# Hybrid stack of attention layers and routed-expert feed-forward layers

A Trainium2 kernel in raw Bass, and a series of changes to it. Each change is traced through the code, then its result is given.

The kernel keeps 2048 tokens of width 128 in `X` as 16 tiles and runs an opening attention layer, then the three entries of `LAYERS`. Five engine programs run side by side, ordered only by counting semaphores; at a phase boundary `phase_end` drains each engine and makes it wait for the others. In the pre-phases PE writes projections into eight PSUM banks, which ACT and DVE evacuate; `b_pre_pe`, `b_pre_act` and `b_pre_dve` pipeline eight groups of two tiles through the banks in `QKB` and `VB` and the `TOK` buffers inside `PR`. The `core_` functions then run softmax attention, with three batches in different stages at once. In the FFN layers `ffn_post_pool` scatters token rows by expert, 23 blocks of 128 rows pass through the expert matmuls, and the results are gathered back into `X`.

## The inputs

The reference program's inputs, by name, type and shape:

~~~text
L0_attn_a_x: float32 [8, 256, 128]
L0_attn_a_Qw: float32 [128, 128]
L0_attn_a_Kw: float32 [128, 128]
L0_attn_a_Vw: float32 [128, 128]
L0_attn_b_W_DQ: float32 [64, 8]
L0_attn_b_W_UQ: float32 [8, 64]
L0_attn_b_W_DKV: float32 [128, 8]
L0_attn_b_W_UKV: float32 [16, 128]
L0_attn_b_W_QR: float32 [64, 8]
L0_attn_b_W_KR: float32 [64, 8]
L0_attn_b_W_O: float32 [8, 8]
L0_attn_b_q_norm_w: float32 [8]
L0_attn_b_k_norm_w: float32 [8]
L0_ffn_ln1_g: float32 [128]
L0_ffn_ln1_b: float32 [128]
L0_ffn_ln2_g: float32 [128]
L0_ffn_ln2_b: float32 [128]
L0_ffn_wq: float32 [128, 128]
L0_ffn_bq: float32 [128]
L0_ffn_wk: float32 [128, 128]
L0_ffn_bk: float32 [128]
L0_ffn_wv: float32 [128, 128]
L0_ffn_bv: float32 [128]
L0_ffn_wo: float32 [128, 128]
L0_ffn_bo: float32 [128]
L0_ffn_gate_w: float32 [128, 8]
L0_ffn_gate_b: float32 [8]
L0_ffn_w1: float32 [8, 128, 512]
L0_ffn_b1: float32 [8, 512]
L0_ffn_w2: float32 [8, 512, 128]
L0_ffn_b2: float32 [8, 128]
~~~

## The kernel

This version passes the check below. Parts that the changes do not touch are left out, as marked.

~~~python
from contextlib import ExitStack
import concourse.bass as bass
from concourse import mybir
F32 = mybir.dt.float32
BF16 = mybir.dt.bfloat16
I32 = mybir.dt.int32
ALU = mybir.AluOpType
ACT = mybir.ActivationFunctionType
AX_X = mybir.AxisListType.X
P = 128
B, S = 8, 256
T = B * S
NT = T // P
CH = 512
NC = T // CH
H, DH = 16, 8
E, F = 8, 512
FC = F // P
NR = NT + E - 1
ROWS = 9 * DH
AUG = ROWS + 2
ROW = P + 1
SLOTS = 3
SLOT = H * S
LN_EPS = 1e-5
RMS_EPS = 1.1920929e-07
NEG = -1e30
HEAD_SCALE = DH ** -0.5
PB = P * S
QPARTS = 5
def at_least(eng, sem, count):
    if isinstance(count, int) and count <= 0:
        return
    eng.wait_ge(sem, count)
def hybrid_block_kernel(nc, a, out):
    ctx = ExitStack()
    with ctx:
        ctx.enter_context(nc.allow_non_contiguous_dma("small weights are laid out on load"))
        def sb(name, shape, dt=F32):
            return ctx.enter_context(nc.sbuf_tensor(name, shape, dt))
        def sems(prefix, names):
            each = {n: ctx.enter_context(nc.semaphore(prefix + "_" + n)) for n in names.split()}
            return each
        q_parts = nc.dram_tensor("q_parts", (B, QPARTS, P * S), BF16, kind="Internal")
        k_parts = nc.dram_tensor("k_parts", (B, 3, P * S), BF16, kind="Internal")
        routed_x = [nc.dram_tensor(f"routed_x{i}", (NR * P, ROW), F32, kind="Internal") for i in range(2)]
        moe_out = nc.dram_tensor("moe_out", (T + NR * P, P), F32, kind="Internal")
        X = sb("X", [P, T])
        HAT = sb("HAT", [P, NT * ROW])
        U = sb("U", [P, T])
        V = sb("V", [P, T])
        XT = sb("XT", [P, T])
        QP = sb("QP", [P, 3 * T], BF16)
        KP = sb("KP", [P, 3 * T], BF16)
        QS = sb("QS", [P, SLOTS * SLOT], BF16)
        KS = sb("KS", [P, SLOTS * SLOT], BF16)
        VP = sb("VP", [P, 2 * H * 32])
        PR = sb("PR", [P, 8 * CH])
        OT = sb("OT", [P, S])
        RC = sb("RC", [P, S])
        RES = sb("RES", [P, 2 * CH])
        MN = sb("MN", [P, 2 * 2 * 8])
        MHI = sb("MHI", [8, 2 * S], BF16)
        MLO = sb("MLO", [8, 2 * S], BF16)
# ... lines 65 to 69 left out
        WN = RES[:, 0:2 * P]
        WQ, WK, WV, WO = (sb(n, [P, P]) for n in ("WQ", "WK", "WV", "WO"))
        GW = sb("GW", [P, E])
        GBR = sb("GBR", [P, E])
        BVR = sb("BVR", [P, P])
        BOR = sb("BOR", [P, P])
        COLS = sb("COLS", [P, 8])
        BQ, BK, G1, BE1, G2, BE2, QNW, KNW = (COLS[:, i:i + 1] for i in range(8))
        EPS = sb("EPS", [P, 2])
        TABLE = sb("TABLE", [P, 1])
        BDQK = sb("BDQK", [P, 2 * P])
        BDQ, BDK = BDQK[:, 0:P], BDQK[:, P:2 * P]
        BDG, BDV, BDO = (sb(n, [P, P]) for n in ("BDG", "BDV", "BDO"))
        SMALL = sb("SMALL", [P, 64])
        IDF = sb("IDF", [P, P])
        IDB = sb("IDB", [P, P], BF16)
        MSK = sb("MSK", [P, 2 * P], BF16)
        MSKT = sb("MSKT", [P, P], BF16)
        TRI = sb("TRI", [P, P], BF16)
        ONB = sb("ONB", [P, P], BF16)
        SELN = [sb(f"SELN{g}", [P, P]) for g in range(2)]
        SELD = [sb(f"SELD{g}", [P, P]) for g in range(2)]
        BLK = sb("BLK", [P, P])
        BLKP = sb("BLKP", [P, P])
        REV = sb("REV", [P, E])
        J128 = sb("J128", [P, NT])
        I24 = sb("I24", [P, NR])
        ST = sb("ST", [P, NT * 6])
        tok = {n: sb("t_" + n, [P, NT]) for n in ("a", "b", "mean", "var", "std", "rstd", "c", "rt", "nm", "rs")}
        R = {n: RES[:, i * P:(i + 1) * P] for i, n in enumerate(("lg", "eq", "hot", "cnt", "s0", "s1", "slot"))}
        HOTB = sb("HOTB", [P, NT * E], BF16)
        RT_ = {n: sb("r_" + n, [P, E]) for n in ("n", "m0", "m1", "base")}
        TOP = sb("TOP", [P, NT])
        SLF = sb("SLF", [P, NT])
        SLOTI = sb("SLOTI", [P, NT], I32)
        CMP = RC[:, 0:NR * E]
        EXF = sb("EXF", [P, NR])
        EXI = sb("EXI", [P, NR], I32)
        IDS = sb("IDS", [P, NR], I32)
        bank = [ctx.enter_context(nc.psum_tensor(f"bank{i}", [P, CH], F32)) for i in range(8)]
        QT = QS[:, 0:2 * T].bitcast(F32)
        KT = QS[:, 2 * T:4 * T].bitcast(F32)
        PA = PR[:, 0:2 * S]
        PT = PR[:, 2 * S:4 * S]
        SQ, TOK = ([PR[:, o + i * CH:o + (i + 1) * CH] for i in range(n)] for o, n in ((0, 2), (2 * CH, 3)))
        MS, SD, INV = ([PR[:, 7 * CH + o + i * 64:7 * CH + o + (i + 1) * 64] for i in range(2)] for o in (0, P, 2 * P))
        KW, KK = PR[:, 5 * CH:6 * CH], PR[:, 6 * CH:7 * CH]
        TWS = V
        XS = [PR[:, i * ROW:(i + 1) * ROW] for i in range(4)]
        XST, YS, W1S, MIDT = ([PR[:, 4 * ROW + o + i * w:4 * ROW + o + (i + 1) * w] for i in range(n)]
                              for o, w, n in ((0, P, 2), (2 * P, P, 4), (6 * P, F, 2), (14 * P, F, 2)))
        FILL = QP[:, 0:2 * NR * ROW].bitcast(F32)
        GATH = XT
        RAW = [RES[:, g * S:(g + 1) * S] for g in range(2)]
        ld = sems("ld", "x wa wb ffn blk small moe zero")
# ... lines 125 to 139 left out
        FFN, ATTN_B = "ffn", "attention b"
        LAYERS = (FFN, ATTN_B, FFN)
        EARLY = 12
        s_out = ctx.enter_context(nc.semaphore("s_out"))
        counts = {"dve": 0, "act": 0}
        def dve_then(dve, ins):
            counts["dve"] += 1
            ins.then_inc(step["dve"], 1)
            dve.wait_ge(step["dve"], counts["dve"])
        def phase_end(eng, own, k):
            eng.drain().then_inc(own, 1)
            for other in (ph["pe"], ph["act"], ph["dve"], ph["pool"], ph["sp"]):
                if other is not own:
                    eng.wait_ge(other, k)
        def clear(eng, phase):
            for sem in phase.values():
                eng.sem_clear(sem)
        def tile_(buf, t, n=1):
            return buf[:, t * P:(t + n) * P]
        def hat_(t):
            return HAT[:, t * ROW:t * ROW + P]
        def stats(dve, src, t):
            return dve.bn_stats(ST[:, 6 * t:6 * t + 6], tile_(src, t))
        def part(buf, c, i):
            return buf[:, 6 * c * S:6 * (c + 1) * S].rearrange("p (b i s) -> p b i s", i=3, s=S)[:, :, i, :]
        def halves(x):
            return x.rearrange("p (b s) -> p b s", s=S)
        def ln_dve(dve, s, src, twice, first=0):
            for t in range(first, NT):
                last = stats(dve, src, t)
            if first < NT:
                dve_then(dve, last)
            st = ST[:, :].rearrange("p (t k) -> p t k", k=6)
            me, ve, mo, vo = (st[:, :, i] for i in (1, 2, 4, 5))
            ta, tb, mean, var = (tok[n][:, :] for n in ("a", "b", "mean", "var"))
            dve.tensor_tensor(ta, me, mo, ALU.subtract)
            dve.tensor_tensor(tb, ve, vo, ALU.add)
            dve_then(dve, dve.tensor_tensor(mean, me, mo, ALU.add))
            dve.tensor_scalar(mean, mean, 0.5, None, ALU.mult)
            dve_then(dve, dve.tensor_tensor(ta, ta, ta, ALU.mult))
            dve_then(dve, dve.scalar_tensor_tensor(out=var, in0=ta, scalar=float(P // 4), in1=tb,
                                                   op0=ALU.mult, op1=ALU.add))
            dve.tensor_scalar(var, var, 1.0 / P, None, ALU.mult).then_inc(s["var"], 1)
            dve.wait_ge(s["std"], 1)
            rstd = tok["rstd"][:, :]
            dve_then(dve, dve.reciprocal(rstd, tok["std"][:, :]))
            scale = rstd
            if twice:
                dve_then(dve, dve.tensor_tensor(ta, var, rstd, ALU.mult))
                dve.tensor_tensor(ta, ta, rstd, ALU.mult).then_inc(s["var2"], 1)
                dve.wait_ge(s["std2"], 1)
                dve_then(dve, dve.reciprocal(tb, tok["c"][:, :]))
                scale = tok["rt"][:, :]
                dve_then(dve, dve.tensor_tensor(scale, tb, rstd, ALU.mult))
            for t in range(NT):
                dve.tensor_scalar(hat_(t), tile_(src, t), mean[:, t:t + 1], scale[:, t:t + 1],
                                  ALU.subtract, ALU.mult).then_inc(s["hat"], 1)
        def ln_act(act, s, twice):
            act.activation(TABLE[:, :], EPS[:, 0:1], ACT.Sqrt)
            act.wait_ge(s["var"], 1)
            act.activation(tok["std"][:, :], tok["var"][:, :], ACT.Sqrt, bias=EPS[:, 0:1]).then_inc(s["std"], 1)
            if twice:
                act.wait_ge(s["var2"], 1)
                act.activation(tok["c"][:, :], tok["a"][:, :], ACT.Sqrt, bias=EPS[:, 0:1]).then_inc(s["std2"], 1)
        def transpose_pe(pe, s):
            for c in range(NC):
                pe.wait_ge(s["hat"], 4 * c + 4)
                for i in range(4):
                    last = pe.transpose(bank[c][:, i * P:(i + 1) * P], hat_(4 * c + i), IDF[:, :])
                last.then_inc(s["xt_ps"], 1)
        def transpose_act(act, s, gain=None, bias=None):
            for c in range(NC):
                act.wait_ge(s["xt_ps"], c + 1)
                dst = XT[:, c * CH:(c + 1) * CH]
                if gain is None:
                    act.activation(dst, bank[c][:, :], ACT.Copy).then_inc(s["xt"], 1)
                else:
                    act.activation(dst, bank[c][:, :], ACT.Identity, scale=gain, bias=bias).then_inc(s["xt"], 1)
        def attn_a_pe(pe):
            s = pa
            transpose_pe(pe, s)
            for c in range(NC):
# ... lines 222 to 230 left out
                for i in range(4):
                    last = pe.matmul(bank[c][:, i * P:(i + 1) * P], tile_(XT, 4 * c + i), wa["Vw"][:, :],
                                     start=True, stop=True)
                last.then_inc(s["v_ps"], 1)
            pe.wait_ge(s["q_ev"], NC)
            pe.wait_ge(s["k_ev"], NC)
            pe.wait_ge(s["v_ev"], NC)
            for step_ in range(NT + 2):
                t = step_
# ... lines 240 to 262 left out
        def attn_a_act(act):
# ... lines 264 to 267 left out
            for c in range(NC):
                act.wait_ge(s["q_ps"], c + 1)
                act.activation(QT[:, c * CH:(c + 1) * CH], bank[4 + c % 2][:, :], ACT.Copy).then_inc(s["q_ev"], 1)
                act.wait_ge(s["v_ps"], c + 1)
                act.activation(V[:, c * CH:(c + 1) * CH], bank[c][:, :], ACT.Copy).then_inc(s["v_ev"], 1)
            act.activation(TABLE[:, :], EPS[:, 0:1], ACT.Exp)
            for t in range(NT + 1):
# ... lines 275 to 312 left out
        def slot_of(b):
            return (b % SLOTS) * SLOT
        def core_pe(pe, s, causal, wout):
# ... lines 316 to 348 left out
            def maxima(b, u):
                pe.wait_ge(s["maxed"], 16 * b + 8 * u + 8)
                at_least(pe, s["m_lo"], 2 * b + u)
                for qt in range(2):
                    last = pe.transpose(bank[5][0:8, u * S + qt * P:u * S + (qt + 1) * P],
                                        MN[:, u * 16 + qt * 8:u * 16 + qt * 8 + 8], IDF[:, :])
                last.then_inc(s["m_t"], 1)
# ... lines 356 to 372 left out
            def select(b, k):
                g = k % 2
                if k == 0:
                    pe.wait_ge(s["raw0"], b + 1)
                    at_least(pe, s["added"], b)
                if k == 1:
                    pe.wait_ge(s["raw1"], b + 1)
                o = (1 - k // 2) * S
                last = pe.matmul(bank[6][:, o:o + S], (SELD, SELN)[k // 2][g][:, :], RAW[g],
                                 start=(g == 0), stop=(g == 1))
                if k == 3:
                    last.then_inc(s["selected"], 1)
            def project(b):
                pe.wait_ge(s["normed"], b + 1)
                for i in range(2):
                    last = pe.matmul(bank[6][:, i * P:(i + 1) * P], OT[:, i * P:(i + 1) * P], wout[:, :],
                                     start=True, stop=True)
                last.then_inc(s["projected"], 1)
            def batch(b, now, before, last_):
                for n in range(H):
                    if now:
                        scores(b, n)
                    if before:
                        shifted(b - 1, n)
                    q, odd = n // 4, n % 2
                    if odd and q == 0 and last_:
                        values(b - 2, 3, n // 2)
                    if odd and q > 0 and before:
                        values(b - 1, q - 1, n // 2 % 2)
                    if n == 1 and before:
                        maxima(b - 1, 1)
                    if n == 9 and now:
                        maxima(b, 0)
                    if n in (6, 7, 8) and last_:
                        select(b - 2, n - 6)
                    if n == 8 and last_:
                        select(b - 2, 3)
                    if n == 14 and last_:
                        project(b - 2)
            pe.wait_ge(s_pre["q_done"], 2 * NC)
            pe.wait_ge(s_pre["v_ev"], NC)
            batch(0, True, False, False)
            batch(1, True, True, False)
            with pe.Fori(2, B) as b:
                batch(b, True, True, True)
            batch(B, False, True, True)
            batch(B + 1, False, False, True)
        def core_act(act, s, causal):
            def exps(b, n):
                act.wait_ge(s["st"], 16 * b + n + 1)
                if n % 4 == 0:
                    at_least(act, s["pv"], 4 * b + n // 4 - 1)
                w = CH - P if causal else CH
                act.activation(PR[:, (n % 8) * CH:(n % 8) * CH + w], bank[2 + n % 2][:, 0:w], ACT.Exp,
                               scale=HEAD_SCALE).then_inc(s["exped"], 1)
            def high(b, u):
                act.wait_ge(s["m_t"], 2 * b + u + 1)
                at_least(act, s["shift1"] if u else s["shift0"], 32 * b)
                act.activation(MHI[:, u * S:(u + 1) * S], bank[5][0:8, u * S:(u + 1) * S], ACT.Copy)\
                    .then_inc(s["m_hi"], 1)
            def raw(b, g):
                act.wait_ge(s["pv"], 4 * b + 2 * g + 2)
                at_least(act, s["selected"], b)
                act.activation(RAW[g], bank[7 if g else 4][:, 0:S], ACT.Copy).then_inc(s["raw1" if g else "raw0"], 1)
            def batch(b, now, before, last_):
                for n in range(H):
                    if before:
                        exps(b - 1, n)
                    if n == 2 and before:
                        high(b - 1, 1)
                    if n == 4 and last_:
                        raw(b - 2, 1)
                    if n == 10 and now:
                        high(b, 0)
                    if n == 13 and before:
                        raw(b - 1, 0)
# ... lines 449 to 455 left out
        def core_dve(dve, s, acc):
# ... lines 457 to 464 left out
            def low(b, u):
                dve.wait_ge(s["m_hi"], 2 * b + u + 1)
                at_least(dve, s["shift1"] if u else s["shift0"], 32 * b)
                dve.tensor_tensor(MLO[:, u * S:(u + 1) * S], bank[5][0:8, u * S:(u + 1) * S],
                                  MHI[:, u * S:(u + 1) * S], ALU.subtract).then_inc(s["m_lo"], 1)
            def invert(b, i):
                dve.wait_ge(s["selected"], b + 1)
                dve.reciprocal(RC[:, i * P:(i + 1) * P], bank[6][:, S + i * P:S + (i + 1) * P]).then_inc(s["inverted"], 1)
            def divide(b):
                dve.wait_ge(s["inverted"], 2 * b + 2)
                at_least(dve, s["projected"], b)
                dve.tensor_tensor(OT[:, :], bank[6][:, 0:S], RC[:, :], ALU.mult).then_inc(s["normed"], 1)
            def add(b):
                dve.wait_ge(s["projected"], b + 1)
                d = acc[:, bass.ds(b * S, S)]
                dve.tensor_tensor(d, d, bank[6][:, 0:S], ALU.add).then_inc(s["added"], 1)
            def batch(b, now, before, last_):
                for n in range(H):
                    if now:
                        maximum(b, n)
                    if n == 3 and before:
                        low(b - 1, 1)
                    if n == 4 and not now and before:
                        dve.wait_ge(s["added"], EARLY // 2)
                        for t in range(EARLY):
                            stats(dve, acc, t)
                    if n in (9, 10) and last_:
                        invert(b - 2, n - 9)
                    if n == 11 and now:
                        low(b, 0)
                    if n == 12 and last_:
                        divide(b - 2)
                    if n == 15 and last_:
                        add(b - 2)
            batch(0, True, False, False)
            batch(1, True, True, False)
            if acc is U:
                dve.wait_ge(s_pre["u0"], NT + 1)
            with dve.Fori(2, B) as b:
                batch(b, True, True, True)
# ... lines 505 to 520 left out
        def core_sp(sp, s, parts):
            def store_parts(c):
                sp.wait_ge(s_pre["q_done"], 2 * (c + 1))
                sp.dma_start(bass.AP(k_parts, 6 * c * PB, [[S, P], [PB, 6], [1, S]]),
                             KP[:, 6 * c * S:6 * (c + 1) * S].rearrange("p (x s) -> p x s", s=S)).then_inc(parts[c], 16)
                for b in (2 * c, 2 * c + 1):
                    for first, n in ((0, 3), (3, 2)):
                        sp.dma_start(bass.AP(q_parts, (QPARTS * b + first) * PB, [[S, P], [PB, n], [1, S]]),
                                     QP[:, 3 * b * S:(3 * b + n) * S].rearrange("p (i s) -> p i s", s=S))\
                            .then_inc(parts[c], 16)
            def load(b):
# ... lines 532 to 534 left out
                for i in range(3):
                    rows = slice(3 * DH * i, 3 * DH * (i + 1))
                    sp.dma_start(QS[rows, o:o + SLOT],
                                 bass.AP(q_parts, (QPARTS * b + i) * PB, [[SLOT, 3 * DH], [1, SLOT]])).then_inc(sem, 16)
                    sp.dma_start(KS[rows, o:o + SLOT],
                                 bass.AP(k_parts, 3 * b * PB, [[SLOT, 3 * DH], [1, SLOT]])).then_inc(sem, 16)
            def ready(b):
                sp.wait_ge((s["qk_in0"], s["qk_in1"])[b % 2], 96 * (b // 2 + 1))
                sp.sem_inc(s["qk_ready"], 1)
            def shift(b, u):
                sp.wait_ge(s["m_lo"], 2 * b + u + 1)
                o = slot_of(b) + u * 8 * S
                for row, m in ((ROWS, MHI), (ROWS + 1, MLO)):
                    sp.dma_start(QS[row:row + 1, o:o + 8 * S].rearrange("o (n t) -> o n t", t=S),
                                 m[:, u * S:(u + 1) * S]).then_inc(s["shift1"] if u else s["shift0"], 16)
# ... lines 550 to 565 left out
        def second_part(act, s, c, i):
            act.wait_ge(s["r2"], 2 * c + i + 1)
            act.activation(part((QP, KP)[i], c, 1), halves(RES[:, i * CH:(i + 1) * CH]), ACT.Copy).then_inc(s["ka"], 1)
        def third_parts(pool, s):
            for c in range(NC):
                for i, buf in enumerate((QP, KP)):
                    pool.wait_ge(s["ka"], 2 * c + i + 1)
                    pool.tensor_tensor(part(buf, c, 2), halves(RES[:, i * CH:(i + 1) * CH]), part(buf, c, 1),
                                       ALU.subtract).then_inc(s["q_done"], 1)
        def ffn_pre_pe(pe, s):
            transpose_pe(pe, s)
            for c in range(NC):
# ... lines 578 to 582 left out
                for i in range(4):
                    last = pe.matmul(bank[c][:, i * P:(i + 1) * P], tile_(XT, 4 * c + i), WV[:, :],
                                     start=True, stop=True)
                last.then_inc(s["v_ps"], 1)
        def ffn_pre_act(act, s):
            ln_act(act, s, True)
            transpose_act(act, s, G1, BE1)
            for c in range(NC):
                for i, (sem, bk, bias, buf) in enumerate(((s["q_ps"], 4, BQ, QP), (s["k_ps"], 6, BK, KP))):
                    act.wait_ge(sem, c + 1)
                    act.activation(part(buf, c, 0), halves(bank[bk + c % 2][:, :]), ACT.Identity, bias=bias)\
                        .then_inc(s["qa"], 1)
                for i in range(2):
                    second_part(act, s, c, i)
        def ffn_pre_dve(dve, s, first):
            ln_dve(dve, s, X, True, first)
            for c in range(NC):
                for i, (bk, bias, buf) in enumerate(((4, BQ, QP), (6, BK, KP))):
                    dve.wait_ge(s["qa"], 2 * c + i + 1)
                    at_least(dve, s["q_done"], 2 * (c - 1) + i + 1)
                    dve.scalar_tensor_tensor(out=halves(RES[:, i * CH:(i + 1) * CH]), in0=halves(bank[bk + c % 2][:, :]),
                                             scalar=bias, in1=part(buf, c, 0), op0=ALU.add, op1=ALU.subtract)\
                        .then_inc(s["r2"], 1)
                dve.wait_ge(s["v_ps"], c + 1)
                dve.tensor_tensor(V[:, c * CH:(c + 1) * CH].rearrange("p (t n) -> p t n", n=P),
                                  bank[c][:, :].rearrange("p (t n) -> p t n", n=P),
                                  BVR[:, :].rearrange("p (o n) -> p o n", o=1).to_broadcast([P, 4, P]), ALU.add)\
                    .then_inc(s["v_ev"], 1)
        def inner_residual(pool, s):
            for t in range(NT):
                pool.wait_ge(s["hat"], t + 1)
                pool.tensor_scalar(tile_(U, t), hat_(t), tok["c"][:, t:t + 1], None, ALU.mult)\
                    .then_inc(s["u0"], 1)
            pool.wait_ge(s["u0"], NT)
            u = U[:, :].rearrange("p (t n) -> p t n", n=P)
            pool.tensor_tensor(u, u, BOR[:, :].rearrange("p (o n) -> p o n", o=1).to_broadcast([P, NT, P]), ALU.add)\
                .then_inc(s["u0"], 1)
        def expert_reg(eng, i):
            return eng.value_load(EXI[0:1, i:i + 1], min_val=0, max_val=E - 1)
        def ffn_post_pe(pe, s, first_layer):
            v = dict(hat=s["v_hat"], xt_ps=s["v_xt_ps"])
            transpose_pe(pe, v)
            for t in range(NT):
                if t % 4 == 0:
                    pe.wait_ge(s["v_xt"], t // 4 + 1)
                last = pe.matmul(bank[4][:, t * E:(t + 1) * E], tile_(XT, t), GW[:, :], start=True, stop=True)
            last.then_inc(s["logits"], 1)
            pe.wait_ge(s["hot"], 1)
            pe.matmul(bank[5][:, 0:P], TRI[:, :], HOTB[:, :], start=True, stop=True)
            pe.matmul(bank[5][:, P:2 * P], ONB[:, :], HOTB[:, :], start=True, stop=True).then_inc(s["prefix"], 1)
            pe.wait_ge(s["experts"], 1)
            if first_layer:
                b_small_pe(pe)
                pe.wait_ge(prep["blocks"], 1)
            xs = (s["xs0"], s["xs1"], s["xs2"], s["xs3"])
            for k in range(NR + 2):
                i = k
                if i < NR:
                    pe.wait_ge(xs[i % 4], 16 * (i // 4 + 1))
                    at_least(pe, s["x_tb"], i - 1)
                    pe.transpose(bank[i % 2][:, 0:P], XS[i % 4][:, 0:P], IDF[:, :]).then_inc(s["x_t"], 1)
                i = k - 1
                if 0 <= i < NR:
                    pe.wait_ge(s["x_tb"], i + 1)
                    pe.wait_ge(s["w1"], i + 1)
                    at_least(pe, s["mid"], i - 1)
                    for c in range(FC):
                        last = pe.matmul(bank[2 + i % 2][:, c * P:(c + 1) * P], W1S[i % 2][:, c * P:(c + 1) * P],
                                         XST[i % 2], start=True, stop=True)
                    last.then_inc(s["up"], 1)
                i = k - 2
                if 0 <= i < NR:
                    e = expert_reg(pe, i)
                    pe.wait_ge(s["relu"], i + 1)
                    at_least(pe, s["y"], i - 1)
                    for c in range(FC):
                        last = pe.matmul(bank[6 + i % 2][:, 0:P], MIDT[i % 2][:, c * P:(c + 1) * P],
                                         W2[:, bass.ds(e * F + c * P, P)], start=(c == 0), stop=(c == FC - 1))
                    last.then_inc(s["down"], 1)
        def ffn_post_act(act, s):
            ln_act(act, dict(var=s["v_var"], std=s["v_std"]), False)
            transpose_act(act, dict(xt_ps=s["v_xt_ps"], xt=s["v_xt"]), G2, BE2)
            for k in range(NR + 1):
# ... lines 666 to 671 left out
                if i >= 0:
                    act.wait_ge(s["mid"], i + 1)
                    act.activation(MIDT[i % 2], MIDT[i % 2], ACT.Relu).then_inc(s["relu"], 1)
        def ffn_post_dve(dve, s, rows, first_layer, last_layer):
            ln_dve(dve, dict(var=s["v_var"], std=s["v_std"], hat=s["v_hat"]), U, False, EARLY)
            dve.wait_ge(s["logits"], 1)
            def te(buf):
                return buf.rearrange("p (t e) -> p t e", e=E)
            def over_t(row):
                return row.rearrange("p (o e) -> p o e", o=1).to_broadcast([P, NT, E])
            def over_e(col):
                return col.rearrange("p (t o) -> p t o", o=1).to_broadcast([P, NT, E])
# ... lines 684 to 729 left out
            def first_weights(i):
                at_least(dve, s["up"], i - 1)
                dve.tensor_copy(W1S[i % 2], W1[:, bass.ds(expert[i] * F, F)]).then_inc(s["w1"], 1)
            first_weights(0)
            first_weights(1)
            for k in range(1, NR + 2):
                i = k - 1
                if i < NR:
# ... lines 738 to 740 left out
                    dve.tensor_tensor(MIDT[i % 2].rearrange("p (c t) -> p c t", t=P),
                                      bank[2 + i % 2][:, :].rearrange("p (c t) -> p c t", t=P),
                                      bias.to_broadcast([P, FC, P]), ALU.add).then_inc(s["mid"], 1)
                    dve.tensor_copy(IDS[:, i:i + 1], XS[i % 4][:, P:ROW].bitcast(I32)).then_inc(s["ids"], 1)
                i = k + 1
# ... lines 746 to 754 left out
            for c in range(NC):
                c4 = slice(c * CH, (c + 1) * CH)
                dve.tensor_tensor(X[:, c4], X[:, c4], U[:, c4], ALU.add).then_inc(s["xu"], 1)
            dve.wait_ge(s["xu"], NC)
            for c in range(NC):
                c4 = slice(c * CH, (c + 1) * CH)
                dve.wait_ge(s[f"back{c}"], 16)
                dve.tensor_tensor(X[:, c4], X[:, c4], GATH[:, c4], ALU.add).then_inc(s["done"], 1)
                if not last_layer:
                    dve.wait_ge(s["done"], c + 1)
                    for t in range(4 * c, 4 * c + 4):
                        stats(dve, X, t)
        def rows_of(t):
            return bass.IndirectOffsetOnAxis(SLOTI[:, t:t + 1], 0)
        def ffn_post_pool(pool, s, rows, rx):
            pool.wait_ge(s["slots"], 1)
            for t in range(NT):
                pool.indirect_dma_start(bass.AP(rx, 0, [[ROW, NR * P], [1, ROW]]), rows_of(t),
                                        HAT[:, t * ROW:(t + 1) * ROW], None).then_inc(rows["scattered"], 16)
            for i in range(NR):
                pool.wait_ge(s["ids"], i + 1)
                pool.wait_ge(s["y"], i + 1)
                pool.indirect_dma_start(bass.AP(moe_out, 0, [[P, T + NR * P], [1, P]]),
                                        bass.IndirectOffsetOnAxis(IDS[:, i:i + 1], 0), YS[i % 4], None)\
                    .then_inc(rows[f"out{i % 4}"], 16)
        def ffn_post_sp(sp, s, rows, rx, last_layer):
            xs = (s["xs0"], s["xs1"], s["xs2"], s["xs3"])
            sp.wait_ge(rows["scattered"], 16 * NT)
            for i in range(NR):
                at_least(sp, s["x_t"], i - 3)
                at_least(sp, s["ids"], i - 3)
                sp.dma_start(XS[i % 4], bass.AP(rx, i * P * ROW, [[ROW, P], [1, ROW]])).then_inc(xs[i % 4], 16)
            for i in range(4):
                sp.wait_ge(rows[f"out{i}"], 16 * ((NR - 1 - i) // 4 + 1))
            for c in range(NC):
                sp.dma_start(GATH[:, c * CH:(c + 1) * CH].rearrange("p (t c) -> p t c", c=P),
                             bass.AP(moe_out, c * CH * P, [[P, P], [P * P, CH // P], [1, P]])).then_inc(s[f"back{c}"], 16)
            if last_layer:
                for c in range(NC):
                    sp.wait_ge(s["done"], c + 1)
                    sp.dma_start(bass.AP(out.tensor, c * CH * P, [[P, P], [P * P, CH // P], [1, P]]),
                                 X[:, c * CH:(c + 1) * CH].rearrange("p (t c) -> p t c", c=P)).then_inc(s_out, 16)
                sp.wait_ge(s_out, 16 * NC)
        def b_small_pe(pe):
            pe.wait_ge(prep["repeated"], 1)
            pe.matmul(bank[7][:, 0:P], TWS[0:64, 0:P], TWS[0:64, P:2 * P], start=True, stop=True)
            pe.matmul(bank[7][:, P:2 * P], TWS[:, 2 * P:3 * P], TWS[:, 3 * P:4 * P], start=True, stop=True)
            pe.matmul(bank[7][:, 2 * P:3 * P], TWS[0:64, 4 * P:5 * P], TWS[0:64, 5 * P:6 * P], start=True, stop=True)
            pe.matmul(bank[7][:, 3 * P:4 * P], TWS[:, 2 * P:3 * P], TWS[:, 6 * P:7 * P], start=True, stop=True)\
                .then_inc(prep["product"], 1)
        GROUPS = NT // 2
        QKB, VB = (7, 0, 3), (1, 2)
        def b_pre_pe(pe, s):
            transpose_pe(pe, s)
            for step_ in range(GROUPS + 3):
                g = step_
                c = g // 2
                if g < GROUPS:
                    pe.wait_ge(s["xt"], 2 if c == 0 else NC)
                    at_least(pe, s["scaled"], g - 2)
                    for i in range(2):
                        last = pe.matmul(bank[QKB[g % 3]][:, i * S:(i + 1) * S], tile_(XT, 2 * g + i), BDQK[:, :],
                                         start=True, stop=True)
                    last.then_inc(s["qk_ps"], 1)
                    if g % 2 == 0:
                        at_least(pe, s["v_ev"], c - 1)
                    for i in range(2):
                        o = (2 * (g % 2) + i) * P
                        last = pe.matmul(bank[VB[c % 2]][:, o:o + P], tile_(XT, 2 * g + i), BDV[:, :],
                                         start=True, stop=True)
                    if g % 2:
                        last.then_inc(s["v_ps"], 1)
                g = step_ - 3
                c = g // 2
                if g >= 0:
                    pe.wait_ge(s["scaled"], g + 1)
                    if g % 2 == 0:
                        at_least(pe, s["r2"], 2 * c - 1)
                        at_least(pe, s["kw"], c)
                    for i in range(2):
                        for x in range(2):
                            o = (2 * (g % 2) + i) * P
                            last = pe.transpose(bank[4 + x][:, o:o + P], TOK[g % 3][:, (2 * i + x) * P:(2 * i + x + 1) * P],
                                                IDF[:, :])
                    last.then_inc(s["turned"], 1)
                    if g % 2 == 0:
                        at_least(pe, s["kk"], c)
                        pe.matmul(bank[6][:, :], BDG[:, :], XT[:, c * CH:(c + 1) * CH], start=True, stop=True)\
                            .then_inc(s["g_ps"], 1)
        def b_pre_act(act, s):
            ln_act(act, s, False)
            transpose_act(act, s)
            for step_ in range(GROUPS + 5):
                g = step_
                if g < GROUPS:
                    act.wait_ge(s["qk_ps"], g + 1)
                    at_least(act, s["ms"], g - 1)
                    act.activation(SQ[g % 2], bank[QKB[g % 3]][:, :], ACT.Square).then_inc(s["sq"], 1)
                g = step_ - 1
                if 0 <= g < GROUPS:
# ... lines 855 to 858 left out
                if step_ % 2 == 0 and 0 <= c < NC:
                    act.wait_ge(s["v_ps"], c + 1)
                    act.activation(V[:, c * CH:(c + 1) * CH], bank[VB[c % 2]][:, :], ACT.Copy).then_inc(s["v_ev"], 1)
                c = (step_ - 6) // 2
                if step_ % 2 == 0 and 0 <= c < NC:
                    second_part(act, s, c, 1)
                c = (step_ - 4) // 2
                if step_ % 2 == 0 and 0 <= c < NC:
                    act.wait_ge(s["turned"], 2 * c + 2)
                    at_least(act, s["kk"], c)
                    act.activation(KW, bank[5][:, :], ACT.Identity, scale=KNW).then_inc(s["kw"], 1)
                    act.activation(part(QP, c, 0), halves(bank[4][:, :]), ACT.Identity, scale=QNW).then_inc(s["qa"], 1)
                c = (step_ - 5) // 2
                if step_ % 2 and 0 <= c < NC:
                    act.wait_ge(s["kk"], c + 1)
                    act.activation(part(KP, c, 0), halves(KK), ACT.Copy).then_inc(s["qa"], 1)
                    second_part(act, s, c, 0)
        def b_small_dve(dve):
            def tiled(dst, src, by_head, n):
                rep = src.rearrange("p (o d) -> p o d", o=1) if by_head else src.rearrange("p (d o) -> p d o", o=1)
                shape = [n, H, DH] if by_head else [n, DH, H]
                view = dst.rearrange("p (a b) -> p a b", b=shape[2])
                return dve.tensor_copy(view, rep.to_broadcast(shape))
            tiled(TWS[0:64, 0:P], SMALL[0:64, 0:8], True, 64)
            tiled(TWS[0:64, P:2 * P], SMALL[0:64, 8:16], False, 64)
            tiled(TWS[:, 2 * P:3 * P], SMALL[:, 16:24], True, P)
            tiled(TWS[:, 3 * P:4 * P], SMALL[:, 24:32], False, P)
            tiled(TWS[0:64, 4 * P:5 * P], SMALL[0:64, 40:48], True, 64)
            tiled(TWS[0:64, 5 * P:6 * P], SMALL[0:64, 48:56], False, 64)
            tiled(TWS[:, 6 * P:7 * P], SMALL[:, 32:40], True, P).then_inc(prep["repeated"], 1)
            dve.tensor_tensor(BDO[:, :].rearrange("p (h o) -> p h o", o=DH),
                              BLK[:, :].rearrange("p (h o) -> p h o", o=DH),
                              SMALL[:, 56:64].rearrange("p (x o) -> p x o", x=1).to_broadcast([P, H, DH]), ALU.mult)
            dve.wait_ge(prep["product"], 1)
            for i, (dst, blk) in enumerate(((BDQ, BLKP), (BDK, BLKP), (BDG, BLKP), (BDV, BLK))):
                last = dve.tensor_tensor(dst[:, :], bank[7][:, i * P:(i + 1) * P], blk[:, :], ALU.mult)
            last.then_inc(prep["blocks"], 1)
        def b_pre_dve(dve, s, first):
            ln_dve(dve, s, X, False, first)
            def by_head(x):
                return x.rearrange("p (y n) -> p y n", n=H)
            for step_ in range(GROUPS + 4):
                g = step_
                if g < GROUPS:
                    dve.wait_ge(s["sq"], g + 1)
                    at_least(dve, s["sd"], g - 1)
                    dve.tensor_reduce(out=by_head(MS[g % 2]), in_=SQ[g % 2].rearrange("p (y d n) -> p y n d", d=DH, n=H),
                                      axis=AX_X, op=ALU.add).then_inc(s["ms"], 1)
                g = step_ - 1
                if 0 <= g < GROUPS:
                    dve.wait_ge(s["sd"], g + 1)
                    dve_then(dve, dve.reciprocal(INV[g % 2], SD[g % 2]))
                    at_least(dve, s["turned"], g - 2)
                    inv = INV[g % 2].rearrange("p (y o n) -> p y o n", o=1, n=H).to_broadcast([P, 4, DH, H])
                    dve.tensor_tensor(TOK[g % 3].rearrange("p (y d n) -> p y d n", d=DH, n=H),
                                      bank[QKB[g % 3]][:, :].rearrange("p (y d n) -> p y d n", d=DH, n=H), inv, ALU.mult)\
                        .then_inc(s["scaled"], 1)
                c = (step_ - 4) // 2
                if step_ % 2 == 0 and 0 <= c < NC:
                    dve.wait_ge(s["g_ps"], c + 1)
                    at_least(dve, s["qa"], 2 * c)
                    at_least(dve, s["r2"], 2 * c)
                    dve.wait_ge(s["kw"], c + 1)
                    dve.tensor_tensor(KK, bank[6][:, :], KW, ALU.add).then_inc(s["kk"], 1)
                    dve.wait_ge(s["qa"], 2 * c + 1)
                    at_least(dve, s["q_done"], 2 * c - 1)
                    dve.scalar_tensor_tensor(out=halves(RES[:, 0:CH]), in0=halves(bank[4][:, :]), scalar=QNW,
                                             in1=part(QP, c, 0), op0=ALU.mult, op1=ALU.subtract).then_inc(s["r2"], 1)
                c = (step_ - 5) // 2
                if step_ % 2 and 0 <= c < NC:
                    dve.wait_ge(s["qa"], 2 * c + 2)
                    at_least(dve, s["q_done"], 2 * c)
                    dve.tensor_tensor(halves(RES[:, CH:2 * CH]), halves(KK), part(KP, c, 0), ALU.subtract)\
                        .then_inc(s["r2"], 1)
        def parts_of(p):
            return (p["parts0"], p["parts1"], p["parts2"], p["parts3"])
        block = ctx.enter_context(nc.Block())
        @block.sync
        def _(sp):
            sp.dma_start(X[:, :].rearrange("p (t c) -> p t c", c=P),
                         bass.AP(a["x"].tensor, 0, [[P, P], [P * P, NT], [1, P]])).then_inc(ld["x"], 16)
            for n in ("Qw", "Kw", "Vw"):
                sp.dma_start(wa[n][:, :], a[n]).then_inc(ld["wa"], 16)
            def column(dst, name, dims, first=0):
                sp.dma_start(dst, bass.AP(a[name].tensor, first, dims)).then_inc(ld["small"], 16)
            def repeated(dst, name, n, sem):
                sp.dma_start(dst, bass.AP(a[name].tensor, 0, [[0, P], [1, n]])).then_inc(sem, 16)
# ... lines 946 to 1002 left out
            def done(ins, k=1):
                nonlocal built
                ins.then_inc(cst["pool"], 1)
                built += 1
                if k:
                    pool.wait_ge(cst["pool"], built)
            def where(buf, pattern, cm, base, op, fill):
                done(pool.affine_select(out=buf, in_=buf, compare_op=op, fill=fill, base=base, pattern=pattern,
                                        channel_multiplier=cm))
# ... lines 1012 to 1101 left out
        def _(pe):
# ... lines 1103 to 1106 left out
            for n, layer in enumerate(LAYERS):
                if layer is ATTN_B:
                    b_pre_pe(pe, s_pre)
                else:
                    ffn_pre_pe(pe, s_pre)
                core_pe(pe, s_core, layer is ATTN_B, BDO if layer is ATTN_B else WO)
                k += 1
                phase_end(pe, ph["pe"], k)
                if layer is FFN:
                    ffn_post_pe(pe, s_post, n == 0)
                k += 1
                phase_end(pe, ph["pe"], k)
_A, _B, _FF = "L0_attn_a_", "L0_attn_b_", "L0_ffn_"
_NAMES = {n: _A + n for n in ("x", "Qw", "Kw", "Vw")}
_NAMES |= {n: _B + n for n in ("W_DQ", "W_UQ", "W_DKV", "W_UKV", "W_QR", "W_KR", "W_O", "q_norm_w", "k_norm_w")}
_NAMES |= {n: _FF + n for n in ("ln1_g", "ln1_b", "ln2_g", "ln2_b", "wq", "bq", "wk", "bk", "wv", "bv", "wo", "bo",
                                "gate_w", "gate_b", "w1", "b1", "w2", "b2")}
def kernel(**inputs):
    import numpy as np
# ... lines 1126 to 1129 left out
    for short, name in _NAMES.items():
        arr = np.ascontiguousarray(inputs[name])
        arrays[f"in_{short}"] = arr
        args[short] = nc.dram_tensor(f"in_{short}", arr.shape, mybir.dt.from_np(arr.dtype), kind="ExternalInput").ap()
    out = nc.dram_tensor("out_x", (B, S, P), F32, kind="ExternalOutput").ap()
# ... lines 1135 to 1138 left out
~~~

## The check

Each version is built for the chip and then run in the instruction-level simulator with its race detector on. The run must end, and the outputs must be finite and agree with the reference within bounds. A version can fail by a data race (a PSUM bank conflict among them), a semaphore race, a deadlock, NaN or inf, wrong values, a read of memory that it has not written, or a refusal by the build. The simulator fills memory that was never written with NaN and refuses most reads of bytes that still belong to an earlier tile.

## Change 1, to the kernel above

~~~diff
--- before.py
+++ after.py
@@ -20,6 +20,7 @@
 ROWS = 9 * DH
 AUG = ROWS + 2
 ROW = P + 1
+WARM = 16
 SLOTS = 3
 SLOT = H * S
 LN_EPS = 1e-5
@@ -201,7 +202,11 @@
             if twice:
                 act.wait_ge(s["var2"], 1)
                 act.activation(tok["c"][:, :], tok["a"][:, :], ACT.Sqrt, bias=EPS[:, 0:1]).then_inc(s["std2"], 1)
+        def warm(pe, n, bk=7):
+            for _ in range(n):
+                pe.matmul(bank[bk][:, 0:S], IDB[:, :], MSK[:, :], start=True, stop=True)
         def transpose_pe(pe, s):
+            warm(pe, WARM)
             for c in range(NC):
                 pe.wait_ge(s["hat"], 4 * c + 4)
                 for i in range(4):
@@ -409,8 +414,10 @@
                         select(b - 2, 3)
                     if n == 14 and last_:
                         project(b - 2)
+            pe.wait_ge(s_pre["v_ev"], NC)
+            pe.wait_ge(s_pre["r2"], 2 * NC)
+            warm(pe, WARM, 0)
             pe.wait_ge(s_pre["q_done"], 2 * NC)
-            pe.wait_ge(s_pre["v_ev"], NC)
             batch(0, True, False, False)
             batch(1, True, True, False)
             with pe.Fori(2, B) as b:
@@ -619,7 +626,7 @@
                 .then_inc(s["u0"], 1)
         def expert_reg(eng, i):
             return eng.value_load(EXI[0:1, i:i + 1], min_val=0, max_val=E - 1)
-        def ffn_post_pe(pe, s, first_layer):
+        def ffn_post_pe(pe, s, rows, first_layer):
             v = dict(hat=s["v_hat"], xt_ps=s["v_xt_ps"])
             transpose_pe(pe, v)
             for t in range(NT):
@@ -634,6 +641,8 @@
             if first_layer:
                 b_small_pe(pe)
                 pe.wait_ge(prep["blocks"], 1)
+            pe.wait_ge(rows["scattered"], 16 * (NT - 2))
+            warm(pe, WARM)
             xs = (s["xs0"], s["xs1"], s["xs2"], s["xs3"])
             for k in range(NR + 2):
                 i = k
@@ -1113,7 +1122,7 @@
                 k += 1
                 phase_end(pe, ph["pe"], k)
                 if layer is FFN:
-                    ffn_post_pe(pe, s_post, n == 0)
+                    ffn_post_pe(pe, s_post, routed[n // 2], n == 0)
                 k += 1
                 phase_end(pe, ph["pe"], k)
 _A, _B, _FF = "L0_attn_a_", "L0_attn_b_", "L0_ffn_"
~~~

The change adds dummy matmuls through a new `warm` function at the start of `transpose_pe`, before the batches of `core_pe`, and in `ffn_post_pe` behind a wait on `rows["scattered"]`. Two things are to be checked: whether every reader of `bank[0]` and `bank[7]` has finished before `warm` writes it, and whether the wait for `16 * (NT - 2)` names a count at which the finished scatters are determined.

`phase_end` drains every engine at the printed layer boundaries and between `core_pe` and `ffn_post_pe`, so no read of `bank[7]` is open when `transpose_pe` starts there. In layer 0 the DVE reads of `bank[7]` end before `prep["blocks"]`, which PE awaits. Before `warm(pe, WARM, 0)`, `v_ev` = 4 covers the FFN read of the `V` product in `bank[0]`, and `r2` = 8 follows the scaling of groups 1, 4 and 7. Both banks are free.

`ffn_post_pool` issues 16 scatters with no wait between them, each adding 16 to `rows["scattered"]`, 256 in all. Under the Trainium skill's page "DMA: Bandwidth & Descriptors", those 16 are single increments from engines that finish independently. A count of 224 can come from the first 14 scatters, from the last 14, or from all 16 with two increments missing from each. The wait names no fixed set, which is a semaphore race.

A chip would not be harmed: `warm` reads only `IDB` and `MSK`, and the `XS` loads wait for `16 * NT`.

Verdict: it fails with a semaphore race.

Result: the version failed with a semaphore race.

~~~text
SemaphoreRace: PE (I-7418) waits for semaphore $215 rows0_scattered >= 224, which can be met by Pool (I-1162) (incremented it to 16), Pool (I-1165) (incremented it to 32), Pool (I-1168) (incremented it to 48), Pool (I-1171) (incremented it to 64), Pool (I-1174) (incremented it to 80), Pool (I-1177) (incremented it to 96), Pool (I-1180) (incremented it to 112), Pool (I-1183) (incremented it to 128), Pool (I-1186) (incremented it to 144), Pool (I-1189) (incremented it to 160), Pool (I-1192) (incremented it to 176), Pool (I-1195) (incremented it to 192), Pool (I-1198) (incremented it to 208), Pool (I-1201) (incremented it to 224) and also by Pool (I-1168) (incremented it to 48), Pool (I-1171) (incremented it to 64), Pool (I-1174) (incremented it to 80), Pool (I-1177) (incremented it to 96), Pool (I-1180) (incremented it to 112), Pool (I-1183) (incremented it to 128), Pool (I-1186) (incremented it to 144), Pool (I-1189) (incremented it to 160), Pool (I-1192) (incremented it to 176), Pool (I-1195) (incremented it to 192), Pool (I-1198) (incremented it to 208), Pool (I-1201) (incremented it to 224), Pool (I-1204) (incremented it to 240), Pool (I-1207) (incremented it to 256): on hardware the wait may pass after either.
~~~

## Change 2, to the kernel above

~~~diff
--- before.py
+++ after.py
@@ -111,8 +111,8 @@
         KT = QS[:, 2 * T:4 * T].bitcast(F32)
         PA = PR[:, 0:2 * S]
         PT = PR[:, 2 * S:4 * S]
-        SQ, TOK = ([PR[:, o + i * CH:o + (i + 1) * CH] for i in range(n)] for o, n in ((0, 2), (2 * CH, 3)))
-        MS, SD, INV = ([PR[:, 7 * CH + o + i * 64:7 * CH + o + (i + 1) * 64] for i in range(2)] for o in (0, P, 2 * P))
+        SQ, TOK = ([PR[:, o + i * CH:o + (i + 1) * CH] for i in range(2)] for o in (0, 2 * CH))
+        MS, SD, INV = ([PR[:, 4 * CH + o + i * 64:4 * CH + o + (i + 1) * 64] for i in range(2)] for o in (0, P, 2 * P))
         KW, KK = PR[:, 5 * CH:6 * CH], PR[:, 6 * CH:7 * CH]
         TWS = V
         XS = [PR[:, i * ROW:(i + 1) * ROW] for i in range(4)]
@@ -806,7 +806,7 @@
         QKB, VB = (7, 0, 3), (1, 2)
         def b_pre_pe(pe, s):
             transpose_pe(pe, s)
-            for step_ in range(GROUPS + 3):
+            for step_ in range(GROUPS + 2):
                 g = step_
                 c = g // 2
                 if g < GROUPS:
@@ -824,7 +824,7 @@
                                          start=True, stop=True)
                     if g % 2:
                         last.then_inc(s["v_ps"], 1)
-                g = step_ - 3
+                g = step_ - 2
                 c = g // 2
                 if g >= 0:
                     pe.wait_ge(s["scaled"], g + 1)
@@ -834,7 +834,7 @@
                     for i in range(2):
                         for x in range(2):
                             o = (2 * (g % 2) + i) * P
-                            last = pe.transpose(bank[4 + x][:, o:o + P], TOK[g % 3][:, (2 * i + x) * P:(2 * i + x + 1) * P],
+                            last = pe.transpose(bank[4 + x][:, o:o + P], TOK[g % 2][:, (2 * i + x) * P:(2 * i + x + 1) * P],
                                                 IDF[:, :])
                     last.then_inc(s["turned"], 1)
                     if g % 2 == 0:
@@ -873,6 +873,8 @@
                     act.wait_ge(s["kk"], c + 1)
                     act.activation(part(KP, c, 0), halves(KK), ACT.Copy).then_inc(s["qa"], 1)
                     second_part(act, s, c, 0)
+                    act.wait_ge(s["v_ps"], c + 1)
+                    act.activation(V[:, c * CH:(c + 1) * CH], bank[VB[c % 2]][:, :], ACT.Copy).then_inc(s["v_ev"], 1)
         def b_small_dve(dve):
             def tiled(dst, src, by_head, n):
                 rep = src.rearrange("p (o d) -> p o d", o=1) if by_head else src.rearrange("p (d o) -> p d o", o=1)
@@ -908,9 +910,9 @@
                 if 0 <= g < GROUPS:
                     dve.wait_ge(s["sd"], g + 1)
                     dve_then(dve, dve.reciprocal(INV[g % 2], SD[g % 2]))
-                    at_least(dve, s["turned"], g - 2)
+                    at_least(dve, s["turned"], g - 1)
                     inv = INV[g % 2].rearrange("p (y o n) -> p y o n", o=1, n=H).to_broadcast([P, 4, DH, H])
-                    dve.tensor_tensor(TOK[g % 3].rearrange("p (y d n) -> p y d n", d=DH, n=H),
+                    dve.tensor_tensor(TOK[g % 2].rearrange("p (y d n) -> p y d n", d=DH, n=H),
                                       bank[QKB[g % 3]][:, :].rearrange("p (y d n) -> p y d n", d=DH, n=H), inv, ALU.mult)\
                         .then_inc(s["scaled"], 1)
                 c = (step_ - 4) // 2
~~~

The change cuts `TOK` to two buffers, moves `MS`, `SD` and `INV`, transposes each group one step earlier in `b_pre_pe`, and adds a `V` copy to the odd steps of `b_pre_act`. Two things are to be checked: whether the wait for `turned` at `g - 1` protects each reused `TOK` buffer without a circular wait, and whether `v_ev` still counts each chunk's evacuation from `bank[VB[c % 2]]` once.

DVE writes group `g` into `TOK[g % 2]` after `turned` = `g - 1`, so groups 0 to `g - 2` are transposed, and `g - 2` was that buffer's last holder. PE transposes `g - 2` in its step `g`, needing `scaled` = `g - 1`. When `g - 2` = 2c it also needs `r2` = 2c - 1 and `kw` = c, made in DVE and ACT step 2c + 2 = `g`, before DVE's step `g + 1` writes group `g`. There is no circle, and `MS`, `SD` and `INV` occupy 384 columns between `TOK` and `KW`.

`v_ev` now rises twice per chunk, eight times in all. The copy itself breaks sooner. At ACT step 5 it has `c` = 0 and reads `bank[1]`, with `v_ps` >= 1 met long before by group 1. ACT has waited for `qk_ps` = 6, so PE is past group 4's `V` matmuls, which replaced half of `bank[1]` with chunk 2.

Group 5's `V` matmuls come after that QK product and fill columns 256 to 511. No wait separates them from ACT's read: one bank is written and read together.

Verdict: it fails with a data race.

Result: the version failed with a data race.

~~~text
PsumBankConflict: PSUM bank conflict (core 0): Activation READ(bank1) and the earlier PE WRITE(bank1) both use PSUM bank 1, partitions 0-31, and nothing orders them: the earlier instruction is PE instruction #1307 and engine Activation is only synchronized with PE instructions through #1305. Two engines may not access one 2048-byte PSUM bank within the same 32-partition quadrant at the same time, reads included and whether or not their bytes overlap (here partitions 0-127 on PE and 0-127 on Activation): the bank is one single-ported RAM per partition and the hardware does not arbitrate. On trn2 the NEFF runs to completion and NRT reports TRAINIUM_NC_ERROR_TYPE_PSUM_COLLISION (NRT_EXEC_COMPLETED_WITH_ERR, code 1004), a colliding read can return corrupted data and a colliding Activation or DVE write is mostly dropped; measured for every pairing of a PE write, an Activation read or write and a DVE read or write in one block, clean across quadrants and across banks. Order the two with a semaphore wait, or put them on different banks. (neuron-cc's scheduler fences such pairs, in a pass concourse does not run; Tile serializes the accesses to each PSUM bank.)
[cut]
~~~

## Change 3, to the kernel above

This one passes the check and is taken as given; a later change starts from it.

~~~diff
--- before.py
+++ after.py
@@ -20,6 +20,7 @@
 ROWS = 9 * DH
 AUG = ROWS + 2
 ROW = P + 1
+WARM = 16
 SLOTS = 3
 SLOT = H * S
 LN_EPS = 1e-5
@@ -201,7 +202,11 @@
             if twice:
                 act.wait_ge(s["var2"], 1)
                 act.activation(tok["c"][:, :], tok["a"][:, :], ACT.Sqrt, bias=EPS[:, 0:1]).then_inc(s["std2"], 1)
+        def warm(pe, n, bk=7):
+            for _ in range(n):
+                pe.matmul(bank[bk][:, 0:S], IDB[:, :], MSK[:, :], start=True, stop=True)
         def transpose_pe(pe, s):
+            warm(pe, WARM)
             for c in range(NC):
                 pe.wait_ge(s["hat"], 4 * c + 4)
                 for i in range(4):
@@ -409,8 +414,10 @@
                         select(b - 2, 3)
                     if n == 14 and last_:
                         project(b - 2)
+            pe.wait_ge(s_pre["v_ev"], NC)
+            pe.wait_ge(s_pre["r2"], 2 * NC)
+            warm(pe, WARM, 0)
             pe.wait_ge(s_pre["q_done"], 2 * NC)
-            pe.wait_ge(s_pre["v_ev"], NC)
             batch(0, True, False, False)
             batch(1, True, True, False)
             with pe.Fori(2, B) as b:
@@ -619,7 +626,7 @@
                 .then_inc(s["u0"], 1)
         def expert_reg(eng, i):
             return eng.value_load(EXI[0:1, i:i + 1], min_val=0, max_val=E - 1)
-        def ffn_post_pe(pe, s, first_layer):
+        def ffn_post_pe(pe, s, rows, first_layer):
             v = dict(hat=s["v_hat"], xt_ps=s["v_xt_ps"])
             transpose_pe(pe, v)
             for t in range(NT):
@@ -634,6 +641,8 @@
             if first_layer:
                 b_small_pe(pe)
                 pe.wait_ge(prep["blocks"], 1)
+            pe.wait_ge(rows["scattered"], 16 * NT)
+            warm(pe, WARM // 2)
             xs = (s["xs0"], s["xs1"], s["xs2"], s["xs3"])
             for k in range(NR + 2):
                 i = k
@@ -1113,7 +1122,7 @@
                 k += 1
                 phase_end(pe, ph["pe"], k)
                 if layer is FFN:
-                    ffn_post_pe(pe, s_post, n == 0)
+                    ffn_post_pe(pe, s_post, routed[n // 2], n == 0)
                 k += 1
                 phase_end(pe, ph["pe"], k)
 _A, _B, _FF = "L0_attn_a_", "L0_attn_b_", "L0_ffn_"
~~~

## Change 4, to the kernel above

~~~diff
--- before.py
+++ after.py
@@ -897,7 +897,7 @@
             ln_dve(dve, s, X, False, first)
             def by_head(x):
                 return x.rearrange("p (y n) -> p y n", n=H)
-            for step_ in range(GROUPS + 4):
+            for step_ in range(GROUPS + 3):
                 g = step_
                 if g < GROUPS:
                     dve.wait_ge(s["sq"], g + 1)
@@ -908,28 +908,29 @@
                 if 0 <= g < GROUPS:
                     dve.wait_ge(s["sd"], g + 1)
                     dve_then(dve, dve.reciprocal(INV[g % 2], SD[g % 2]))
-                    at_least(dve, s["turned"], g - 2)
+                    at_least(dve, s["turned"], g - 1)
                     inv = INV[g % 2].rearrange("p (y o n) -> p y o n", o=1, n=H).to_broadcast([P, 4, DH, H])
-                    dve.tensor_tensor(TOK[g % 3].rearrange("p (y d n) -> p y d n", d=DH, n=H),
+                    dve.tensor_tensor(TOK[g % 2].rearrange("p (y d n) -> p y d n", d=DH, n=H),
                                       bank[QKB[g % 3]][:, :].rearrange("p (y d n) -> p y d n", d=DH, n=H), inv, ALU.mult)\
                         .then_inc(s["scaled"], 1)
+                if step_ % 2 or step_ < 4:
+                    continue
                 c = (step_ - 4) // 2
-                if step_ % 2 == 0 and 0 <= c < NC:
-                    dve.wait_ge(s["g_ps"], c + 1)
-                    at_least(dve, s["qa"], 2 * c)
-                    at_least(dve, s["r2"], 2 * c)
-                    dve.wait_ge(s["kw"], c + 1)
-                    dve.tensor_tensor(KK, bank[6][:, :], KW, ALU.add).then_inc(s["kk"], 1)
-                    dve.wait_ge(s["qa"], 2 * c + 1)
-                    at_least(dve, s["q_done"], 2 * c - 1)
-                    dve.scalar_tensor_tensor(out=halves(RES[:, 0:CH]), in0=halves(bank[4][:, :]), scalar=QNW,
-                                             in1=part(QP, c, 0), op0=ALU.mult, op1=ALU.subtract).then_inc(s["r2"], 1)
-                c = (step_ - 5) // 2
-                if step_ % 2 and 0 <= c < NC:
-                    dve.wait_ge(s["qa"], 2 * c + 2)
-                    at_least(dve, s["q_done"], 2 * c)
-                    dve.tensor_tensor(halves(RES[:, CH:2 * CH]), halves(KK), part(KP, c, 0), ALU.subtract)\
-                        .then_inc(s["r2"], 1)
+                dve.wait_ge(s["turned"], 2 * c + 2)
+                dve.wait_ge(s["g_ps"], c + 1)
+                at_least(dve, s["qa"], 2 * c)
+                at_least(dve, s["r2"], 2 * c)
+                dve.wait_ge(s["kw"], c + 1)
+                dve.tensor_tensor(KK, bank[6][:, :], KW, ALU.add).then_inc(s["kk"], 1)
+                dve.wait_ge(s["qa"], 2 * c + 1)
+                at_least(dve, s["q_done"], 2 * c - 1)
+                dve.scalar_tensor_tensor(out=halves(RES[:, 0:CH]), in0=halves(bank[4][:, :]), scalar=QNW,
+                                         in1=part(QP, c, 0), op0=ALU.mult, op1=ALU.subtract).then_inc(s["r2"], 1)
+                dve.wait_ge(s["kk"], c + 1)
+                dve.wait_ge(s["qa"], 2 * c + 2)
+                at_least(dve, s["q_done"], 2 * c)
+                dve.tensor_tensor(halves(RES[:, CH:2 * CH]), halves(KK), part(KP, c, 0), ALU.subtract)\
+                    .then_inc(s["r2"], 1)
         def parts_of(p):
             return (p["parts0"], p["parts1"], p["parts2"], p["parts3"])
         block = ctx.enter_context(nc.Block())
~~~

The change makes `b_pre_dve` write `TOK[g % 2]` after waiting for `turned` at `g - 1`, and merges its two per-chunk blocks into one on even steps. Two things are to be checked: whether the `TOK` buffer that `b_pre_pe` transposes for each group is the one written for it, and whether the merged waits on `turned`, `kk` and `qa` can all be met without a cycle across engines.

DVE still has three `TOK` buffers but writes groups 0 to 4 into `TOK[0]`, `TOK[1]`, `TOK[0]`, `TOK[1]`, `TOK[0]`. `b_pre_pe` is unchanged and transposes `TOK[g % 3]`, so it reads 0, 1, 2, 0, 1. For group 4, DVE waits for `turned` = 3, meaning groups 0, 1 and 2, and writes `TOK[0]`. PE transposes group 3 from `TOK[0]` after `scaled` = 4, which DVE gave before group 4. Neither wait orders that read of `PR` against the write: a data race.

Group 2 is also read from `TOK[2]`, which `b_pre_dve` never writes. That shows only as wrong outputs at the end, whereas the race is met at DVE step 5.

In the merged block at DVE step 2c + 4, `kk` = c + 1 is posted by the block itself. `qa` = 2c + 2 comes from ACT step 2c + 5, whose square, where there is one, needs PE's group 2c + 5. That group needs `scaled` = 2c + 3, already posted by DVE. The awaited `turned` = 2c + 2 is PE step 2c + 4. These waits form no cycle.

Verdict: it fails with a data race.

Result: the version failed with a data race.

~~~text
RaceCondition: Single-core race (core 0)
WRITE(PR) without proper synchronization with prior op READ(PR) which is PE instruction #1312, but this WRITE is only synchronized with PE instructions through #1306.
Prior Instruction I-8569 :  PE Matmult wait:S[p_scaled]>=4 out=[dt.float32@bank4_set+256:[[512, 128], [1, 128]]] in=[dt.float32@IDF_set:[[128, 128], [1, 128]], dt.float32@PR_set+1024:[[4096, 128], [1, 128]]] start_tensor_calc=True stop_tensor_calc=True is_transpose=True tile_size=(128, 128) tile_position=(0, 0) 
Current Instruction I-4475 : DVE TensorTensor wait:S[p_turned]>=3 out=[dt.float32@PR_set+1024:[[4096, 128], [1, 512]]] in=[dt.float32@bank0_set:[[512, 128], [1, 512]], dt.float32@PR_set+3840:[[4096, 128], [16, 4], [0, 8], [1, 16]]] op=AluOpType.mult  update:S[p_scaled]++1
~~~

## Change 5, to the kernel above

~~~diff
--- before.py
+++ after.py
@@ -834,7 +834,7 @@
                     for i in range(2):
                         for x in range(2):
                             o = (2 * (g % 2) + i) * P
-                            last = pe.transpose(bank[4 + x][:, o:o + P], TOK[g % 3][:, (2 * i + x) * P:(2 * i + x + 1) * P],
+                            last = pe.transpose(bank[4 + x][:, o:o + P], TOK[g % 2][:, (2 * i + x) * P:(2 * i + x + 1) * P],
                                                 IDF[:, :])
                     last.then_inc(s["turned"], 1)
                     if g % 2 == 0:
@@ -908,9 +908,9 @@
                 if 0 <= g < GROUPS:
                     dve.wait_ge(s["sd"], g + 1)
                     dve_then(dve, dve.reciprocal(INV[g % 2], SD[g % 2]))
-                    at_least(dve, s["turned"], g - 2)
+                    at_least(dve, s["turned"], g - 1)
                     inv = INV[g % 2].rearrange("p (y o n) -> p y o n", o=1, n=H).to_broadcast([P, 4, DH, H])
-                    dve.tensor_tensor(TOK[g % 3].rearrange("p (y d n) -> p y d n", d=DH, n=H),
+                    dve.tensor_tensor(TOK[g % 2].rearrange("p (y d n) -> p y d n", d=DH, n=H),
                                       bank[QKB[g % 3]][:, :].rearrange("p (y d n) -> p y d n", d=DH, n=H), inv, ALU.mult)\
                         .then_inc(s["scaled"], 1)
                 c = (step_ - 4) // 2
~~~

The change indexes `TOK` by `g % 2` in `b_pre_pe` and `b_pre_dve`, and raises the wait on `turned` before each write to `g - 1`. Two things are to be checked: whether that wait guarantees that the group last held in the `TOK` buffer has been transposed, and whether `b_pre_pe`, which transposes group `step_ - 3`, can reach the awaited `turned` count without itself waiting for the blocked write.

PE increments `turned` on the last transpose of each group, and matmuls complete in program order, so `turned` = `g - 1` means groups 0 to `g - 2` are transposed. `TOK[g % 2]` last held group `g - 2`. For group 4 that is `TOK[0]`, `turned` = 3 and group 2. PE reads the same index after `scaled` = `g + 1`, so it takes the group just written there, and the write of group `g + 2` waits for that read.

DVE writes group `g` in its step `g + 1`. PE transposes group `g - 2` in its step `g + 1`. The QK product ahead of it needs `scaled` = `g - 1`, and the transposes need the same count, both satisfied by group `g - 2`. If `g - 2` = 2c, PE also needs `r2` = 2c - 1 and `kw` = c.

The first is made in DVE step 2c + 2 = `g`, before the blocked step. The second is ACT step `g`, which awaits `turned` = 2c, given by PE step `g`. None of these waits depends on the write of group `g`, so PE reaches the count and the write proceeds.

Verdict: it passes the check.

Result: the version passed the check.

## Change 6, on top of change 3

~~~diff
--- before.py
+++ after.py
@@ -626,7 +626,7 @@
                 .then_inc(s["u0"], 1)
         def expert_reg(eng, i):
             return eng.value_load(EXI[0:1, i:i + 1], min_val=0, max_val=E - 1)
-        def ffn_post_pe(pe, s, rows, first_layer):
+        def ffn_post_pe(pe, s, first_layer):
             v = dict(hat=s["v_hat"], xt_ps=s["v_xt_ps"])
             transpose_pe(pe, v)
             for t in range(NT):
@@ -641,8 +641,6 @@
             if first_layer:
                 b_small_pe(pe)
                 pe.wait_ge(prep["blocks"], 1)
-            pe.wait_ge(rows["scattered"], 16 * NT)
-            warm(pe, WARM // 2)
             xs = (s["xs0"], s["xs1"], s["xs2"], s["xs3"])
             for k in range(NR + 2):
                 i = k
@@ -1122,7 +1120,7 @@
                 k += 1
                 phase_end(pe, ph["pe"], k)
                 if layer is FFN:
-                    ffn_post_pe(pe, s_post, routed[n // 2], n == 0)
+                    ffn_post_pe(pe, s_post, n == 0)
                 k += 1
                 phase_end(pe, ph["pe"], k)
 _A, _B, _FF = "L0_attn_a_", "L0_attn_b_", "L0_ffn_"
~~~

The change removes from `ffn_post_pe` the wait on `rows["scattered"]`, the `warm` call behind it and the `rows` parameter, keeping the other `warm` calls. Two things are to be checked: whether the transposes of `XS` are still ordered after the scatter through `ffn_post_sp` and the `xs` semaphores, and whether the remaining `warm` calls write `bank[0]` and `bank[7]` only when no reader is pending.

`ffn_post_sp` begins with `sp.wait_ge(rows["scattered"], 16 * NT)`: 256, the total of 16 scatters of 16 each. Only then does it load `XS[i % 4]` and increment `xs[i % 4]` by 16. PE transposes block `i` after `xs[i % 4]` reaches `16 * (i // 4 + 1)`. Load `i + 4` waits for `x_t` = `i + 1`, so each `xs` semaphore has one load in flight and each count names one load. The chain from scatter to load to transpose does not need the deleted wait, and no other line of `ffn_post_pe` uses `rows`.

For `bank[7]`, `phase_end` drains all engines before `ffn_post_pe` and between layers, so the 16 matmuls in `transpose_pe` meet no reader; `b_small_pe` and QK group 0 later overwrite with `start=True`.

For `bank[0]`, `v_ev` = 4 covers DVE's read of the FFN `V` product, and the eighth `r2` follows `qa` = 8, behind ACT's `XT` copy. In the attention layer DVE has waited for `sq` = 8, and PE for `scaled` = 8, so the squares and scalings of groups 1, 4 and 7 are done.

Verdict: it passes the check.

Result: the version passed the check.

## Change 7, on top of change 5

~~~diff
--- before.py
+++ after.py
@@ -806,7 +806,7 @@
         QKB, VB = (7, 0, 3), (1, 2)
         def b_pre_pe(pe, s):
             transpose_pe(pe, s)
-            for step_ in range(GROUPS + 3):
+            for step_ in range(GROUPS + 2):
                 g = step_
                 c = g // 2
                 if g < GROUPS:
@@ -834,7 +834,7 @@
                     for i in range(2):
                         for x in range(2):
                             o = (2 * (g % 2) + i) * P
-                            last = pe.transpose(bank[4 + x][:, o:o + P], TOK[g % 2][:, (2 * i + x) * P:(2 * i + x + 1) * P],
+                            last = pe.transpose(bank[4 + x][:, o:o + P], TOK[g % 3][:, (2 * i + x) * P:(2 * i + x + 1) * P],
                                                 IDF[:, :])
                     last.then_inc(s["turned"], 1)
                     if g % 2 == 0:
~~~

The change shortens the `b_pre_pe` loop to `GROUPS + 2` steps and indexes the transposed `TOK` buffer by `g % 3`. Two things are to be checked: whether the loop, with `g = step_ - 3`, still transposes every group that the waits on `turned` require, and whether `TOK[g % 3]` is the buffer into which `b_pre_dve` wrote group `g`.

The loop now runs steps 0 to 9, and `g = step_ - 3` ends at 6. PE makes seven `turned` increments, while ACT's `act.wait_ge(s["turned"], 2 * c + 2)` asks for 8 at chunk 3. Group 7 is never transposed and that wait cannot be met. It lies at ACT step 10, and the next place breaks sooner.

In the version it starts from, `b_pre_dve` writes `TOK[g % 2]`, so groups 0 to 4 go to buffers 0, 1, 0, 1, 0. PE now reads `TOK[g % 3]`: buffers 0, 1, 2, 0, 1. Group 2 is taken from `TOK[2]`, which `b_pre_dve` never writes; that would show only in the outputs.

At DVE step 5 group 4 is written into `TOK[0]` after `turned` = 3, which covers groups 0, 1 and 2. PE transposes group 3 from that same `TOK[0]` in its step 6, after `scaled` = 4, a count that DVE gave for group 3. No wait orders this read against group 4's write, so the two race on `PR`, several steps before ACT would stall.

Verdict: it fails with a data race.

Result: the version failed with a data race.

~~~text
RaceCondition: Single-core race (core 0)
WRITE(PR) without proper synchronization with prior op READ(PR) which is PE instruction #1312, but this WRITE is only synchronized with PE instructions through #1306.
Prior Instruction I-8561 :  PE Matmult wait:S[p_scaled]>=4 out=[dt.float32@bank4_set+256:[[512, 128], [1, 128]]] in=[dt.float32@IDF_set:[[128, 128], [1, 128]], dt.float32@PR_set+1024:[[4096, 128], [1, 128]]] start_tensor_calc=True stop_tensor_calc=True is_transpose=True tile_size=(128, 128) tile_position=(0, 0) 
Current Instruction I-4471 : DVE TensorTensor wait:S[p_turned]>=3 out=[dt.float32@PR_set+1024:[[4096, 128], [1, 512]]] in=[dt.float32@bank0_set:[[512, 128], [1, 512]], dt.float32@PR_set+3840:[[4096, 128], [16, 4], [0, 8], [1, 16]]] op=AluOpType.mult  update:S[p_scaled]++1
~~~
